# Tighter drain schedule for the first mixture-of-experts layer: earlier transpose and down-projection, a smaller offset for the second layer, and two gate-sigmoid buffers

A Trainium2 kernel in raw Bass, reviewed for correctness before it was run.

## The reference

~~~python
import numpy as np
import jax
import jax.numpy as jnp
def _softmax(x, axis=-1):
    return jax.nn.softmax(x, axis=axis)
def _gelu(x):
    return jax.nn.gelu(x, approximate=True)
def _silu(x):
    return jax.nn.silu(x)
def _sigmoid(x):
    return jax.nn.sigmoid(x)
def _layernorm(x, axis=-1, eps=1e-05):
    m = jnp.mean(x, axis=axis, keepdims=True)
    v = jnp.var(x, axis=axis, keepdims=True)
    return (x - m) / jnp.sqrt(v + eps)
def _scatter_add(tgt, idx, src, axis=0):
    return tgt.at[idx].add(src)
def _segment_sum(src, seg, n):
    return jax.ops.segment_sum(src, seg, n)
kernel_name = 'mk_adaln_ffn_d2_seqx_r8_d4e09d'
def setup_inputs(seed: int=0):
    np.random.seed(seed)
    _w = jnp.asarray
    def _rec_inputs():
        import jax
        import jax.numpy as jnp
        _rk = jax.random.key(seed)
        x = -1.394e-06 + 0.9999 * jax.random.normal(jax.random.fold_in(_rk, 1), (4, 256, 256), jnp.float32)
        _lenS = 256 - jax.random.randint(jax.random.fold_in(_rk, 7), (4,), 0, max(1, 256 // 4) + 1, jnp.int32)
        _lenS2 = 256 - jax.random.randint(jax.random.fold_in(_rk, 8), (4,), 0, max(1, 256 // 4) + 1, jnp.int32)
        cond_2048 = -0.00499425 + 1.0058 * jax.random.normal(jax.random.fold_in(_rk, 11), (4, 256), jnp.float32)
        return (x, cond_2048)
    x, cond_2048 = _rec_inputs()
    def _L0_cond_setup():
        import jax, jax.numpy as jnp
        import numpy as np
        B, T, D = (16, 128, 256)
        key = jax.random.key(seed)
        k0, k1, k2, k3 = jax.random.split(key, 4)
        scale = 1.0 / np.sqrt(D)
        return {'initial_state': jax.random.normal(k0, (B, D), jnp.float32), 'inputs': jax.random.normal(k1, (B, T, D), jnp.float32), 'W_ih': jax.random.normal(k2, (D, 3 * D), jnp.float32) * scale, 'W_hh': jax.random.normal(k3, (D, 3 * D), jnp.float32) * scale, 'b_ih': jnp.zeros((3 * D,), jnp.float32), 'b_hh': jnp.zeros((3 * D,), jnp.float32)}
    _L0_cond_all = _L0_cond_setup()
    _L0_cond_in = {k: v for k, v in _L0_cond_all.items() if k in ('W_ih', 'W_hh', 'b_ih', 'b_hh')}
    del _L0_cond_all
    def _L0_ffn_setup():
        import jax, jax.numpy as jnp
        import numpy as np
        B, S, D, I, E, K = (4, 128, 256, 128, 8, 2)
        key = jax.random.key(seed)
        ks = jax.random.split(key, 7)
        def w(k, shape, fan_in):
            return jax.random.normal(k, shape, dtype=jnp.float32) * fan_in ** (-0.5)
        return {'hidden_states': jax.random.normal(ks[0], (B, S, D), dtype=jnp.float32), 'router_w': w(ks[1], (D, E), D), 'gate_up_w': w(ks[2], (E, D, 2 * I), D), 'down_w': w(ks[3], (E, I, D), I), 'shared_gate_w': w(ks[4], (D, I), D), 'shared_up_w': w(ks[5], (D, I), D), 'shared_down_w': w(ks[6], (I, D), I)}
    _L0_ffn_all = _L0_ffn_setup()
    _L0_ffn_in = {k: v for k, v in _L0_ffn_all.items() if k in ('router_w', 'gate_up_w', 'down_w', 'shared_gate_w', 'shared_up_w', 'shared_down_w')}
    del _L0_ffn_all
    def _L1_cond_setup():
        import jax, jax.numpy as jnp
        import numpy as np
        key = jax.random.key(seed)
        k1, k2, k3 = jax.random.split(key, 3)
        B, L, D, K = (4, 512, 256, 4)
        x = jax.random.normal(k1, (B, L, D), dtype=jnp.float32)
        w = jax.random.normal(k2, (K, 1, D), dtype=jnp.float32) * 0.1
        b = jax.random.normal(k3, (D,), dtype=jnp.float32) * 0.1
        return {'x': x, 'w': w, 'b': b}
    _L1_cond_all = _L1_cond_setup()
    _L1_cond_in = {k: v for k, v in _L1_cond_all.items() if k in ('b',)}
    del _L1_cond_all
    def _L1_ffn_setup():
        import jax, jax.numpy as jnp
        import numpy as np
        H = 256
        E = 8
        K = 2
        I = 16
        key = jax.random.key(seed)
        k1, k2, k3, k4 = jax.random.split(key, 4)
        B, T = (2, 512)
        x = jax.random.normal(k1, (B, T, H), dtype=jnp.float32)
        router_w = jax.random.normal(k2, (E, H), dtype=jnp.float32) / np.sqrt(H)
        down_w = jax.random.normal(k3, (E, I, H), dtype=jnp.float32) / np.sqrt(H)
        up_w = jax.random.normal(k4, (E, H, I), dtype=jnp.float32) / np.sqrt(I)
        return {'x': x, 'router_w': router_w, 'down_w': down_w, 'up_w': up_w}
    _L1_ffn_all = _L1_ffn_setup()
    _L1_ffn_in = {k: v for k, v in _L1_ffn_all.items() if k in ('router_w', 'down_w', 'up_w')}
    del _L1_ffn_all
    return {'x': x, 'cond_2048': cond_2048, 'L0_cond_W_ih': _L0_cond_in['W_ih'], 'L0_cond_W_hh': _L0_cond_in['W_hh'], 'L0_cond_b_ih': _L0_cond_in['b_ih'], 'L0_cond_b_hh': _L0_cond_in['b_hh'], 'L0_ffn_router_w': _L0_ffn_in['router_w'], 'L0_ffn_gate_up_w': _L0_ffn_in['gate_up_w'], 'L0_ffn_down_w': _L0_ffn_in['down_w'], 'L0_ffn_shared_gate_w': _L0_ffn_in['shared_gate_w'], 'L0_ffn_shared_up_w': _L0_ffn_in['shared_up_w'], 'L0_ffn_shared_down_w': _L0_ffn_in['shared_down_w'], 'L1_cond_b': _L1_cond_in['b'], 'L1_ffn_router_w': _L1_ffn_in['router_w'], 'L1_ffn_down_w': _L1_ffn_in['down_w'], 'L1_ffn_up_w': _L1_ffn_in['up_w']}
def reference(x, cond_2048, L0_cond_W_ih, L0_cond_W_hh, L0_cond_b_ih, L0_cond_b_hh, L0_ffn_router_w, L0_ffn_gate_up_w, L0_ffn_down_w, L0_ffn_shared_gate_w, L0_ffn_shared_up_w, L0_ffn_shared_down_w, L1_cond_b, L1_ffn_router_w, L1_ffn_down_w, L1_ffn_up_w):
    import jax
    import jax.numpy as jnp
    def _L0_cond_ref(initial_state, inputs, W_ih, W_hh, b_ih, b_hh):
        import jax, jax.numpy as jnp
        import numpy as np
        B, T, D = (16, 128, 256)
        def cell(h, x):
            gi = x @ W_ih + b_ih
            gh = h @ W_hh + b_hh
            i_r, i_z, i_n = jnp.split(gi, 3, axis=-1)
            h_r, h_z, h_n = jnp.split(gh, 3, axis=-1)
            r = jax.nn.sigmoid(i_r + h_r)
            z = jax.nn.sigmoid(i_z + h_z)
            n = jnp.tanh(i_n + r * h_n)
            h_new = (1.0 - z) * n + z * h
            return (h_new, h_new)
        xs = jnp.swapaxes(inputs, 0, 1)
        _, hs = jax.lax.scan(cell, initial_state, xs)
        return jnp.swapaxes(hs, 0, 1)
    def _L0_ffn_ref(hidden_states, router_w, gate_up_w, down_w, shared_gate_w, shared_up_w, shared_down_w):
        import jax, jax.numpy as jnp
        import numpy as np
        B, S, D, I, E, K = (4, 128, 256, 128, 8, 2)
        Bb, Ss, Dd = hidden_states.shape
        x = hidden_states.reshape(-1, Dd)
        T = x.shape[0]
        shared = jax.nn.silu(x @ shared_gate_w) * (x @ shared_up_w) @ shared_down_w
        logits = x @ router_w
        top_val, top_idx = jax.lax.top_k(logits, K)
        probs = jnp.zeros_like(logits).at[jnp.arange(T)[:, None], top_idx].set(jax.nn.sigmoid(top_val))
        xin = probs.T[:, :, None] * x[None]
        gu = jnp.einsum('etd,edf->etf', xin, gate_up_w)
        gate, up = jnp.split(gu, 2, axis=-1)
        h = jax.nn.silu(gate) * up
        expert_out = jnp.einsum('eti,eid->etd', h, down_w)
        combined = shared + expert_out.sum(axis=0)
        return combined.reshape(Bb, Ss, Dd)
    def _L1_cond_ref(x, w, b):
        import jax, jax.numpy as jnp
        import numpy as np
        K = w.shape[0]
        D = x.shape[-1]
        y = jax.lax.conv_general_dilated(x, w, window_strides=(1,), padding=[(K - 1, 0)], feature_group_count=D, dimension_numbers=('NWC', 'WIO', 'NWC'))
        return y + b
    def _L1_ffn_ref(x, router_w, down_w, up_w):
        import jax, jax.numpy as jnp
        import numpy as np
        H = 256
        E = 8
        K = 2
        I = 16
        logits = jnp.einsum('bth,eh->bte', x, router_w)
        weights = jax.nn.softmax(logits, axis=-1)
        top_w, top_idx = jax.lax.top_k(weights, K)
        topk_mask = jnp.sum(jax.nn.one_hot(top_idx, E, dtype=x.dtype), axis=-2)
        gate = weights * topk_mask
        h = jnp.einsum('bth,eih->beti', x, down_w)
        a = jax.nn.silu(h)
        expert_out = jnp.einsum('beti,ehi->beth', a, up_w)
        out = jnp.einsum('beth,bte->bth', expert_out, gate)
        return out
    x = x + _L0_ffn_ref(_L0_cond_ref(cond_2048, x, L0_cond_W_ih, L0_cond_W_hh, L0_cond_b_ih, L0_cond_b_hh), L0_ffn_router_w, L0_ffn_gate_up_w, L0_ffn_down_w, L0_ffn_shared_gate_w, L0_ffn_shared_up_w, L0_ffn_shared_down_w)
    x = x + _L1_ffn_ref(_L1_cond_ref(x, cond_2048[:, None, :], L1_cond_b), L1_ffn_router_w, L1_ffn_down_w, L1_ffn_up_w)
    return x
_drawn_inputs = setup_inputs
def setup_inputs(seed=0):
    import zlib
    import numpy as np
    out = dict(_drawn_inputs(seed))
    spreads = {'L0_cond_b_ih': (0.0, 0.1), 'L0_cond_b_hh': (0.0, 0.1)}
    factors = {}
    for name, (base, spread) in spreads.items():
        noise = np.random.default_rng([zlib.crc32(name.encode()), seed]).standard_normal(out[name].shape)
        drawn = base * np.exp(spread * noise) if base else spread * noise
        out[name] = jnp.asarray(drawn.astype(out[name].dtype))
    for name, factor in factors.items():
        out[name] = (out[name] * factor).astype(out[name].dtype)
    return out
~~~

## The kernel before

This version passed the check below.

Parts that the change does not touch are left out, as marked.

~~~python
from contextlib import ExitStack
import concourse.bass as bass
from concourse import mybir
F32 = mybir.dt.float32
ALU = mybir.AluOpType
ACT = mybir.ActivationFunctionType
AX = mybir.AxisListType
P = 128
B = 4
D = 256
T = 256
HALVES = D // P
STEPS = P // B
CHUNKS = T // STEPS
G3 = 3 * D
HB = HALVES * B
QUADS = 4
QF = P // QUADS
BLOCK = HALVES * QF
E0, I0 = 8, 128
E1, I1 = 8, 16
UNITS = E0 + 1
TAPS = 4
CARRY = (TAPS - 1) * B
def build(nc, x_c, small_d, bias_d, w_ih_d, w_hh_d, r0_d, gu_d, dn_d, sg_d, su_d, sd_d, r1_d, d1_d, u1_d, out_c):
    with ExitStack() as ctx:
        def sb(name, shape, dt=F32):
            return ctx.enter_context(nc.sbuf_tensor(name, shape, dt))
        def bank(name, shape):
            return ctx.enter_context(nc.psum_tensor(name, shape, F32))
        def sem(name):
            return ctx.enter_context(nc.semaphore(name))
        w_ih = sb("w_ih", [P, HALVES, G3])
        w_hh = sb("w_hh", [P, HALVES, G3])
        gate_up = sb("gate_up", [P, UNITS, HALVES, 2 * I0])
        down = sb("down", [P, UNITS, D])
        router0 = sb("router0", [P, HALVES, E0])
        proj1 = sb("proj1", [P, HALVES, E1 * I1 + E1])
        up1 = sb("up1", [P, D])
        ident = sb("ident", [P, P])
        ones = sb("ones", [P, HALVES, P])
        z_bias_rows = sb("z_bias_rows", [1, 2, D])
        z_bias = sb("z_bias", [1, D])
        r_bias = sb("r_bias", [P, HALVES])
        small = sb("small", [P, HALVES, B + 5])
        cond = small[:, :, 0:B]
        b_in, b_hn, conv_b, b_ir, b_hr = (small[:, :, B + i] for i in range(5))
        table_warm = sb("table_warm", [P, 1])
        before = sb("before", [P, E0, E0])
        hid = [sb(f"hid{i}", [P, 3 * HB + 2]) for i in range(2)]
        turned_r = sb("turned_r", [P, BLOCK])
        r_arg = sb("r_arg", [P, HALVES, B])
        z_rows = sb("z_rows", [P, BLOCK])
        cand_mul = sb("cand_mul", [P, 4 * HB])
        cand_in = sb("cand_in", [P, (STEPS - 1) * 4 * HB + 4 * BLOCK])
        cand_out = sb("cand_out", [P, 4 * HB])
        upd_mul = sb("upd_mul", [P, 3 * BLOCK])
        gi_z = sb("gi_z", [P, D])
        gi_r = sb("gi_r", [P, HALVES, STEPS, B])
        hist = sb("hist", [P, HALVES, P])
        moe0_x = sb("moe0_x", [P, HALVES, P])
        x_pre = sb("x_pre", [P, HALVES, P])
        x_res = sb("x_res", [P, HALVES, P])
        x1 = sb("x1", [P, HALVES, CARRY + P])
        logits0 = sb("logits0", [P, E0])
        sig0 = sb("sig0", [P, E0])
        pairs = sb("pairs", [P, E0, 2, E0])
        rank = sb("rank", [P, E0])
        probs = sb("probs", [P, E0])
        sig_gate = sb("sig_gate", [P, I0])
        act_gate = sb("act_gate", [P, I0])
        hidden0 = [sb(f"hidden0_{i}", [P, I0]) for i in range(2)]
        hidden0_c = [sb(f"hidden0_c_{i}", [P, P]) for i in range(2)]
        y = sb("y", [P, HALVES, P])
        hx1 = sb("hx1", [P, E1 * I1 + E1])
        top1 = sb("top1", [P, 1])
        neg_top1 = sb("neg_top1", [P, 1])
        sig_up = sb("sig_up", [P, E1])
        sig_dn = sb("sig_dn", [P, E1])
        expd = sb("expd", [P, E1])
        total = sb("total", [P, 1])
        chosen = sb("chosen", [P, E1])
        gate1 = sb("gate1", [P, E1])
        sig_hx = sb("sig_hx", [P, E1 * I1])
        act1 = sb("act1", [P, E1 * I1])
        gated1 = sb("gated1", [P, E1 * I1])
        gated1_c = sb("gated1_c", [P, P])
        out_sb = sb("out_sb", [P, HALVES, P])
        ps_r = bank("ps_r", [P, 512])
        ps_hn = bank("ps_hn", [P, 512])
        ps_z = bank("ps_z", [P, 512])
        ps_gi = bank("ps_gi", [P, 512])
        ps_gu = bank("ps_gu", [P, 512])
        ps_t = bank("ps_t", [P, 512])
        ps_moe0 = bank("ps_moe0", [P, 512])
        ps_moe1 = bank("ps_moe1", [P, 512])
        loaded_gru = sem("loaded_gru")
        loaded_in = sem("loaded_in")
        loaded_small = sem("loaded_small")
        loaded_moe = sem("loaded_moe")
# ... lines 101 to 131 left out
        act_gate_ready = sem("act_gate_ready")
        hidden0_ready = sem("hidden0_ready")
        hidden0_turned = sem("hidden0_turned")
        hidden0_c_ready = sem("hidden0_c_ready")
# ... lines 136 to 152 left out
        WARM_UPS = 5
        SMALL_LOADS, MOE_LOADS = 2, 9
        CLEARS, BIASES, POOL_CONSTS = 10, 2 + HALVES, 5
        CONV_OPS = HALVES * TAPS
        TAIL_BANKS = 4
        RANK_OPS = 4
        RANK1_OPS = 3
        SOFT_OPS = 6
        def gate_cols(w, k, gate, quad):
            cols = w[:, k, gate * D:(gate + 1) * D] if k is not None else w[:, gate * D:(gate + 1) * D]
            return cols.rearrange("p (c q f) -> p c q f", c=HALVES, q=QUADS)[:, :, quad, :]
        def gate_out(ps, quad):
            return ps[QF * quad:QF * quad + B, 0:BLOCK].rearrange("p (c f) -> p c f", c=HALVES)
        def slot(buf, slots, i):
            return buf.rearrange("p (b c n) -> p c b n", c=HALVES, n=slots)[:, :, :, i]
        def hid_cols(i, k=None):
            h = slot(hid[i % 2][:, 2:2 + 3 * HB], 3, 0)
            return h if k is None else h[:, k, :]
        def turned_slot(buf, slots, i):
            return buf.rearrange("p (f c n) -> p c f n", c=HALVES, n=slots)[:, :, :, i]
        def halves_of(block):
            return block.rearrange("p (c f) -> p c f", c=HALVES)
        def step_slots(i, half):
            steps = cand_in[:, 0:STEPS * 4 * HB].rearrange("p (s b c n) -> p s b c n", s=STEPS, b=B, c=HALVES)
            return steps[:, :, :, half, i]
        def runs_after(n, least):
            return not isinstance(n, int) or n >= least
        FIRST_LOOP, LAST_LOOP = 2, CHUNKS - 2
        def iterations(eng, run):
            run(0, gru=True, pre=True, moe0=False, moe1=False)
            run(1, gru=True, pre=True, moe0=True, moe1=False)
            with eng.Fori(FIRST_LOOP, LAST_LOOP + 1) as c:
                run(c, gru=True, pre=True, moe0=True, moe1=True)
            run(CHUNKS - 1, gru=True, pre=False, moe0=True, moe1=True)
            run(CHUNKS, gru=False, pre=False, moe0=True, moe1=True)
            run(CHUNKS + 1, gru=False, pre=False, moe0=False, moe1=True)
        def turn_at(gru):
            return 3 if gru else 8
        def down_at(gru):
            return 5 if gru else 11
        TAIL_STEPS = 3 * (UNITS - 1) + down_at(False) + 1
        def gu_bank(u, gru):
            return ps_gu if gru else (ps_gu, ps_z, ps_r, ps_hn)[u % TAIL_BANKS]
        def moe1_step(s, moe0, gru):
            return s - 6 if moe0 and not gru else s
        def turned_bank(u, gru):
            return ps_t if gru or u % 2 == 0 else ps_gi
        def rank0_at(gru):
            return 2 if gru else 1
        def unit_of(s, at):
            u, rest = divmod(s - at, 3)
            return u if rest == 0 and 0 <= u < UNITS else None
        block = ctx.enter_context(nc.Block())
        @block.sync
        def _(sp):
            sp.dma_start(small[:, :, :], small_d).then_inc(loaded_small, 16)
            sp.dma_start(z_bias_rows[:, :, :], bias_d).then_inc(loaded_small, 16)
            sp.dma_start(x_pre[:, :, :], x_c[0].rearrange("p (c t) -> p c t", c=HALVES)).then_inc(x_pre_loaded, 16)
            sp.dma_start(w_ih[:, :, :], w_ih_d).then_inc(loaded_in, 16)
            sp.dma_start(w_hh[:, :, :], w_hh_d).then_inc(loaded_gru, 16)
            def run(c, gru, pre, moe0, moe1):
                if pre:
                    sp.wait_ge(in_summed, c + 1)
                    sp.dma_start(x_pre[:, :, :], x_c[c + 1].rearrange("p (c t) -> p c t", c=HALVES))\
                      .then_inc(x_pre_loaded, 16)
                if isinstance(c, int) and c == 0:
                    sp.dma_start(gate_up[:, 1:UNITS, :, :], gu_d).then_inc(loaded_moe, 16)
                    sp.dma_start(down[:, 1:UNITS, :], dn_d).then_inc(loaded_moe, 16)
                    sp.dma_start(router0[:, :, :], r0_d).then_inc(loaded_moe, 16)
                    sp.dma_start(gate_up[:, 0, :, 0:I0], sg_d).then_inc(loaded_moe, 16)
                    sp.dma_start(gate_up[:, 0, :, I0:2 * I0], su_d).then_inc(loaded_moe, 16)
                    sp.dma_start(down[:, 0, :], sd_d).then_inc(loaded_moe, 16)
                    sp.dma_start(proj1[:, :, 0:E1 * I1], d1_d).then_inc(loaded_moe, 16)
                    sp.dma_start(proj1[:, :, E1 * I1:E1 * I1 + E1], r1_d).then_inc(loaded_moe, 16)
                    sp.dma_start(up1[:, :], u1_d).then_inc(loaded_moe, 16)
                if moe0:
                    if runs_after(c, 2):
                        sp.wait_ge(x1_ready, c - 1)
                    sp.dma_start(x_res[:, :, :], x_c[c - 1].rearrange("p (c t) -> p c t", c=HALVES))\
# ... lines 232 to 239 left out
        def _(pool):
# ... lines 241 to 246 left out
            nc.gpsimd.affine_select(out=before[:, :, :], in_=before[:, :, :], compare_op=ALU.is_gt, fill=0.0, base=0,
                                    pattern=[[1, E0], [-1, E0]], channel_multiplier=0).then_inc(pool_const, 1)
            def run(c, gru, pre, moe0, moe1):
                if not gru:
                    return
                for s in range(STEPS):
                    pool.wait_ge(h_ready, STEPS * c + s + 2)
                    nc.gpsimd.tensor_tensor(hist[:, :, B * s:B * s + B], hid_cols(s + 1), ones[:, :, 0:B], ALU.mult)\
                      .then_inc(hist_kept, 1)
                if isinstance(c, int) and c == CHUNKS - 1:
                    return
                if runs_after(c, 1):
                    pool.wait_ge(gu_summed, UNITS * c)
                pool.wait_ge(hist_kept, STEPS * (c + 1))
                nc.gpsimd.tensor_tensor(moe0_x[:, :, :], hist[:, :, :], ones[:, :, :], ALU.mult)\
                  .then_inc(moe0_x_ready, 1)
                pool.wait_ge(moe0_x_ready, c + 1)
            iterations(pool, run)
        @block.scalar
        def _(act):
            def copy_gi_z(q):
                act.wait_ge(gi_summed, q + 1)
                if runs_after(q, 1):
                    act.wait_ge(gi_used, q)
                nc.scalar.activation(gi_z[:, :], ps_gi[:, 0:D], ACT.Copy).then_inc(gi_z_ready, 1)
            def place_gi_r(q):
# ... lines 273 to 277 left out
            def place_in(q):
                act.wait_ge(in_summed, q + 1)
                for half in range(HALVES):
                    nc.scalar.activation(step_slots(2, half),
                                         ps_moe1[:, half * P:(half + 1) * P].rearrange("p (s b) -> p s b", b=B),
                                         ACT.Identity, bias=b_in[:, half:half + 1]).then_inc(in_ready, 1)
            act.wait_ge(biases_ready, BIASES)
            nc.scalar.activation(table_warm[:, :], b_in[:, 0:1], ACT.Sigmoid)
            copy_gi_z(0)
            place_gi_r(0)
            place_in(0)
            def gru_step(c, s):
                n = STEPS * c + s
                act.wait_ge(r_arg_ready, n + 1)
                nc.scalar.activation(slot(cand_mul[:, :], 4, 2), r_arg[:, :, :], ACT.Sigmoid).then_inc(cand_parts, 1)
                act.wait_ge(z_summed, n + 1)
                nc.scalar.activation(z_rows[:, :], ps_z[:, 0:BLOCK], ACT.Sigmoid).then_inc(z_rows_ready, 1)
                act.wait_ge(arg_ready, n + 1)
                four_in = cand_out[:, :].rearrange("p (j four) -> p j four", four=4)[:, :, 2:4]
                trip_out = hid[s % 2][:, 2:2 + 3 * HB].rearrange("p (j three) -> p j three", three=3)[:, :, 1:3]
                nc.scalar.activation(trip_out, four_in, ACT.Tanh, scale=-1.0).then_inc(upd_parts, 1)
            def run(c, gru, pre, moe0, moe1):
                for s in range(STEPS if gru else TAIL_STEPS):
                    if gru:
                        gru_step(c, s)
                    if moe0:
                        q = c - 1
                        if s == rank0_at(gru):
                            act.wait_ge(logits0_ready, q + 1)
                            nc.scalar.activation(sig0[:, :], logits0[:, :], ACT.Sigmoid).then_inc(sig0_ready, 1)
                        u = unit_of(s, 1)
                        if u is not None:
                            n = UNITS * q + u
                            act.wait_ge(gu_summed, n + 1)
                            if u == 0:
                                if runs_after(q, 1):
                                    act.wait_ge(hidden0_ready, n)
                                nc.scalar.activation(sig_gate[:, :], gu_bank(u, gru)[:, 0:I0], ACT.Sigmoid)\
                                  .then_inc(sig_gate_ready, 1)
                            else:
                                act.wait_ge(hidden0_ready, n)
                                if u == 1:
                                    act.wait_ge(rank0_step, RANK_OPS * (q + 1))
                                nc.scalar.activation(sig_gate[:, :], gu_bank(u, gru)[:, 0:I0], ACT.Sigmoid,
                                                     scale=probs[:, u - 1:u]).then_inc(sig_gate_ready, 1)
                        u = unit_of(s, turn_at(gru))
                        if u is not None:
                            n = UNITS * q + u
                            act.wait_ge(hidden0_turned, n + 1)
                            free = n if gru or u == 0 else n - 1
                            if runs_after(free, 1):
                                act.wait_ge(down_summed, free)
                            nc.scalar.activation(hidden0_c[u % 2][:, :], turned_bank(u, gru)[:, 0:P], ACT.Copy)\
                              .then_inc(hidden0_c_ready, 1)
                    if moe1:
                        q = c - 2
                        step = moe1_step(s, moe0, gru)
                        if step == 13:
                            act.wait_ge(top1_ready, 2 * (q + 1))
                            nc.scalar.activation(sig_up[:, :], hx1[:, E1 * I1:E1 * I1 + E1], ACT.Sigmoid,
                                                 bias=neg_top1[:, 0:1]).then_inc(exp_ready, 1)
                            nc.scalar.activation(sig_dn[:, :], hx1[:, E1 * I1:E1 * I1 + E1], ACT.Sigmoid,
                                                 bias=top1[:, 0:1], scale=-1.0).then_inc(exp_ready, 1)
                            nc.scalar.activation(sig_hx[:, :], hx1[:, 0:E1 * I1], ACT.Sigmoid).then_inc(sig_hx_ready, 1)
                        if step == 19:
                            act.wait_ge(gated1_turned, q + 1)
                            nc.scalar.activation(gated1_c[:, :], ps_moe1[:, D:D + P], ACT.Copy).then_inc(gated1_c_ready, 1)
                    if pre:
                        if s == STEPS - 2:
                            copy_gi_z(c + 1)
                        if s == STEPS - 1:
                            place_gi_r(c + 1)
                            place_in(c + 1)
            iterations(act, run)
        @block.vector
        def _(dve):
# ... lines 354 to 377 left out
                dve.wait_ge(r_turned, n + 1)
                nc.vector.tensor_tensor(r_arg[:, :, :], halves_of(turned_r[:, :])[:, :, 0:B], gi_r[:, :, s, :], ALU.add)\
                  .then_inc(r_arg_ready, 1)
                dve.wait_ge(hn_summed, n + 1)
                nc.vector.transpose(turned_slot(cand_in[:, 4 * HB * s:4 * HB * s + 4 * BLOCK], 4, 1),
                                    halves_of(ps_hn[:, 0:BLOCK])).then_inc(cand_parts, 1)
            def candidate(c, n, s):
                dve.wait_ge(cand_parts, 2 * (n + 1))
                if s == 0:
                    dve.wait_ge(in_ready, HALVES * (c + 1))
                nc.vector.tensor_tensor_scan(cand_out[:, :], cand_mul[:, :], cand_in[:, 4 * HB * s:4 * HB * (s + 1)],
                                             0.0, ALU.mult, ALU.add).then_inc(arg_ready, 1)
            def turn_z(n):
                dve.wait_ge(z_rows_ready, n + 1)
                nc.vector.transpose(turned_slot(upd_mul[:, :], 3, 2), halves_of(z_rows[:, :])).then_inc(upd_parts, 1)
            def update(n, s):
                dve.wait_ge(upd_parts, 2 * (n + 1))
                if runs_after(n, 2):
                    dve.wait_ge(hist_kept, n - 1)
                nc.vector.tensor_tensor_scan(hid[(s + 1) % 2][:, 0:3 * HB], upd_mul[:, 0:3 * HB],
                                             hid[s % 2][:, 2:2 + 3 * HB], 0.0, ALU.mult, ALU.add).then_inc(h_ready, 1)
            def compare(values, which, op):
                at_j = values[:, None, :].to_broadcast([P, E0, E0])
                at_e = values[:, :, None].to_broadcast([P, E0, E0])
                return nc.vector.tensor_tensor(pairs[:, :, which, :], at_j, at_e, op)
            def unit_hidden(q, u, gru):
                n = UNITS * q + u
                ps_unit = gu_bank(u, gru)
                dve.wait_ge(sig_gate_ready, n + 1)
                if u == 0:
                    nc.vector.tensor_tensor(act_gate[:, :], ps_unit[:, 0:I0], sig_gate[:, :], ALU.mult)\
                      .then_inc(act_gate_ready, 1)
                else:
                    nc.vector.scalar_tensor_tensor(act_gate[:, :], ps_unit[:, 0:I0], probs[:, u - 1:u], sig_gate[:, :],
                                                   ALU.mult, ALU.mult).then_inc(act_gate_ready, 1)
                dve.wait_ge(act_gate_ready, n + 1)
                turned_units = n if gru or u == 0 else n - 1
                if runs_after(turned_units, 1):
                    dve.wait_ge(hidden0_turned, turned_units)
                if u == 0:
                    nc.vector.tensor_tensor(hidden0[u % 2][:, :], ps_unit[:, I0:2 * I0], act_gate[:, :], ALU.mult)\
                      .then_inc(hidden0_ready, 1)
                else:
                    nc.vector.scalar_tensor_tensor(hidden0[u % 2][:, :], ps_unit[:, I0:2 * I0], probs[:, u - 1:u],
                                                   act_gate[:, :], ALU.mult, ALU.mult).then_inc(hidden0_ready, 1)
            def moe0_part(q, s, gru):
                if s == rank0_at(gru):
                    dve.wait_ge(logits0_summed, q + 1)
                    nc.vector.tensor_copy(logits0[:, :], ps_t[:, 0:E0]).then_inc(logits0_ready, 1)
                if s == rank0_at(gru) + 1:
                    dve.wait_ge(logits0_ready, q + 1)
                    compare(logits0, 0, ALU.is_gt)
                    compare(logits0, 1, ALU.is_equal).then_inc(rank0_step, 1)
                    dve.wait_ge(rank0_step, RANK_OPS * q + 1)
                    nc.vector.tensor_tensor(pairs[:, :, 1, :], pairs[:, :, 1, :], before[:, :, :], ALU.mult)\
                      .then_inc(rank0_step, 1)
                if s == rank0_at(gru) + 2:
                    dve.wait_ge(rank0_step, RANK_OPS * q + 2)
                    nc.vector.tensor_reduce(rank[:, :], pairs[:, :, :, :], AX.XY, ALU.add).then_inc(rank0_step, 1)
                    dve.wait_ge(rank0_step, RANK_OPS * q + 3)
                    dve.wait_ge(sig0_ready, q + 1)
                    nc.vector.scalar_tensor_tensor(probs[:, :], rank[:, :], 1.5, sig0[:, :], ALU.is_lt, ALU.mult)\
                      .then_inc(rank0_step, 1)
                u = unit_of(s, 2)
                if u is not None:
                    unit_hidden(q, u, gru)
                if s == (STEPS - 2 if gru else TAIL_STEPS - 1):
                    dve.wait_ge(down_summed, UNITS * (q + 1))
                    dve.wait_ge(x_res_loaded, 16 * (q + 1))
                    if runs_after(q, 1):
                        dve.wait_ge(carried, q)
                    nc.vector.tensor_tensor(x1[:, :, CARRY:CARRY + P],
                                            ps_moe0[:, 0:D].rearrange("p (c t) -> p c t", c=HALVES), x_res[:, :, :],
                                            ALU.add).then_inc(x1_ready, 1)
            def conv(q, tap):
                for half in range(HALVES):
                    src = x1[:, half, B * tap:B * tap + P]
                    w = cond[:, half, tap:tap + 1]
                    if tap == 0:
                        if runs_after(q, 1):
                            dve.wait_ge(proj1_summed, q)
                        nc.vector.tensor_scalar(y[:, half, :], src, w, conv_b[:, half:half + 1], ALU.mult, ALU.add)\
                          .then_inc(conv_step, 1)
                    else:
                        dve.wait_ge(conv_step, CONV_OPS * q + HALVES * (tap - 1) + half + 1)
                        nc.vector.scalar_tensor_tensor(y[:, half, :], src, w, y[:, half, :], ALU.mult, ALU.add)\
                          .then_inc(conv_step, 1)
            def moe1_part(q, s):
# ... lines 466 to 470 left out
                if s == 12:
# ... lines 472 to 476 left out
                    dve.wait_ge(top1_ready, 2 * q + 1)
                    nc.vector.tensor_scalar(neg_top1[:, :], top1[:, :], -1.0, None, ALU.mult).then_inc(top1_ready, 1)
                if s == 13:
                    compare(logits, 1, ALU.is_equal).then_inc(rank1_step, 1)
                    dve.wait_ge(rank1_step, RANK1_OPS * q + 1)
                    nc.vector.tensor_tensor(pairs[:, :, 1, :], pairs[:, :, 1, :], before[:, :, :], ALU.mult)\
                      .then_inc(rank1_step, 1)
                if s == 15:
# ... lines 485 to 488 left out
                    dve.wait_ge(soft_step, SOFT_OPS * q + 1)
                    nc.vector.tensor_tensor(expd[:, :], sig_up[:, :], sig_dn[:, :], ALU.mult).then_inc(soft_step, 1)
                    dve.wait_ge(soft_step, SOFT_OPS * q + 2)
                    nc.vector.tensor_reduce(total[:, :], expd[:, :], AX.X, ALU.add).then_inc(soft_step, 1)
                if s == 16:
                    dve.wait_ge(rank1_step, RANK1_OPS * (q + 1))
                    nc.vector.scalar_tensor_tensor(chosen[:, :], rank[:, :], 1.5, expd[:, :], ALU.is_lt, ALU.mult)\
                      .then_inc(soft_step, 1)
                    dve.wait_ge(soft_step, SOFT_OPS * q + 3)
                    nc.vector.reciprocal(total[:, :], total[:, :]).then_inc(soft_step, 1)
                    dve.wait_ge(sig_hx_ready, q + 1)
                    nc.vector.tensor_tensor(act1[:, :], hx1[:, 0:E1 * I1], sig_hx[:, :], ALU.mult)\
                      .then_inc(act1_ready, 1)
                    dve.wait_ge(soft_step, SOFT_OPS * q + 5)
                    nc.vector.tensor_scalar(gate1[:, :], chosen[:, :], total[:, 0:1], None, ALU.mult)\
                      .then_inc(soft_step, 1)
                if s == 18:
                    dve.wait_ge(act1_ready, q + 1)
                    dve.wait_ge(soft_step, SOFT_OPS * (q + 1))
                    nc.vector.tensor_tensor(gated1[:, :].rearrange("p (e i) -> p e i", e=E1),
                                            act1[:, :].rearrange("p (e i) -> p e i", e=E1),
                                            gate1[:, :, None].to_broadcast([P, E1, I1]), ALU.mult)\
                      .then_inc(gated1_ready, 1)
                if s == 24:
                    dve.wait_ge(moe1_summed, q + 1)
                    if runs_after(q, 1):
                        dve.wait_ge(stored, 16 * q)
                    nc.vector.tensor_tensor(out_sb[:, :, :], ps_moe1[:, 0:D].rearrange("p (c t) -> p c t", c=HALVES),
                                            x1[:, :, CARRY:CARRY + P], ALU.add).then_inc(out_ready, 1)
                if s == 25:
                    nc.vector.tensor_copy(x1[:, :, 0:CARRY], x1[:, :, P:P + CARRY]).then_inc(carried, 1)
            def run(c, gru, pre, moe0, moe1):
                for s in range(STEPS if gru else TAIL_STEPS):
                    if gru:
                        n = STEPS * c + s
# ... lines 524 to 526 left out
                        update(n, s)
                    if moe0:
                        moe0_part(c - 1, s, gru)
                    if moe1:
                        moe1_part(c - 2, moe1_step(s, moe0, gru))
            iterations(dve, run)
        @block.tensor
        def _(pe):
            def input_z(q, s):
                n = STEPS * q + s
                if s == 0:
                    pe.wait_ge(gi_z_ready, q + 1)
                if runs_after(n, 1):
                    pe.wait_ge(z_rows_ready, n)
                for quad in range(QUADS):
# ... lines 542 to 546 left out
            def gru_step(c, s):
                n = STEPS * c + s
                pe.wait_ge(h_ready, n + 1)
                for ps, gate, summed in ((ps_r, 0, r_summed), (ps_hn, 2, hn_summed), (ps_z, 1, z_summed)):
                    for k in range(HALVES):
                        for quad in range(QUADS):
                            last = nc.tensor.matmul(gate_out(ps, quad), hid_cols(s, k), gate_cols(w_hh, k, gate, quad),
                                                    start=(gate != 1 and k == 0), stop=(k == HALVES - 1),
                                                    skip_group_check=True)
                    last.then_inc(summed, 1)
            COLS = D // P
            PRE_PARTS = COLS + HALVES * COLS + HALVES * HALVES
            def pre_rz(q, j):
                if j == 0:
                    if runs_after(q, 1):
                        pe.wait_ge(gi_z_ready, q)
                        pe.wait_ge(gi_r_ready, HALVES * q)
# ... lines 564 to 569 left out
                elif k < HALVES:
                    nc.tensor.matmul(ps_gi[:, P * col:P * (col + 1)], x_pre[:, k, :],
                                     w_ih[:, k, D + P * col:D + P * (col + 1)], start=False, stop=(k == HALVES - 1),
                                     skip_group_check=True)
                else:
                    half, k = divmod(j - COLS - HALVES * COLS, HALVES)
                    last = nc.tensor.matmul(ps_gi[:, D + half * P:D + (half + 1) * P],
# ... lines 577 to 580 left out
            def pre_in(q, j, moe1_done):
                half, k = j // HALVES, j % HALVES
                if j == 0:
                    if runs_after(q, 1):
                        pe.wait_ge(in_ready, HALVES * q)
                    if moe1_done is not None:
                        pe.wait_ge(out_ready, moe1_done)
                last = nc.tensor.matmul(ps_moe1[:, half * P:(half + 1) * P],
# ... lines 589 to 592 left out
            def moe0_logits(q, x):
                if runs_after(q, 1):
                    pe.wait_ge(hidden0_c_ready, UNITS * q)
                for k in range(HALVES):
# ... lines 597 to 599 left out
            def moe0_part(q, s, gru):
                x = moe0_x if gru else hist
                if s == 0 and gru:
                    pe.wait_ge(moe0_x_ready, q + 1)
                elif s == 0:
                    pe.wait_ge(hist_kept, T)
                    moe0_logits(q, x)
                u = unit_of(s, 0)
                if u is not None:
                    n = UNITS * q + u - (0 if gru else TAIL_BANKS - 1)
                    if runs_after(n, 1):
                        pe.wait_ge(hidden0_ready, n)
                    nc.tensor.matmul(gu_bank(u, gru)[:, 0:2 * I0], x[:, 0, :], gate_up[:, u, 0, :], start=True,
                                     stop=False)
                u = unit_of(s, 1)
                if u is not None:
                    last = nc.tensor.matmul(gu_bank(u, gru)[:, 0:2 * I0], x[:, 1, :], gate_up[:, u, 1, :],
                                            start=False, stop=True)
                    last.then_inc(gu_summed, 1)
                if s == 2 and gru:
                    moe0_logits(q, x)
                u = unit_of(s, turn_at(gru))
                if u is not None:
                    n = UNITS * q + u
                    pe.wait_ge(hidden0_ready, n + 1)
                    if u == 0:
                        pe.wait_ge(logits0_ready, q + 1)
                    else:
                        pe.wait_ge(hidden0_c_ready, n if gru else n - 1)
                    nc.tensor.transpose(turned_bank(u, gru)[:, 0:P], hidden0[u % 2][:, :], ident[:, :]).then_inc(hidden0_turned, 1)
                u = unit_of(s, down_at(gru))
                if u is not None:
                    n = UNITS * q + u
                    pe.wait_ge(hidden0_c_ready, n + 1)
                    if u == 0 and runs_after(q, 1):
                        pe.wait_ge(x1_ready, q)
                    for half in range(HALVES):
                        last = nc.tensor.matmul(ps_moe0[:, half * P:(half + 1) * P],
                                                down[:, u, half * P:(half + 1) * P], hidden0_c[u % 2][:, :],
                                                start=(u == 0 and half == 0), stop=(u == UNITS - 1),
                                                skip_group_check=True)
                    last.then_inc(down_summed, 1)
            def moe1_part(q, s):
                if s in (8, 10):
                    k = (8, 10).index(s)
                    if k == 0:
                        pe.wait_ge(conv_step, CONV_OPS * (q + 1))
                        placed = min(q + 3, CHUNKS) if isinstance(q, int) else q + 3
                        pe.wait_ge(in_ready, HALVES * placed)
                        if runs_after(q, 1):
                            pe.wait_ge(out_ready, q)
                    last = nc.tensor.matmul(ps_moe1[:, 0:E1 * I1 + E1], y[:, k, :], proj1[:, k, :], start=(k == 0),
# ... lines 652 to 666 left out
            RZ_AT = (1, 2, 4, 5, 7, 11, 13, 14, 16, 17)
            IN_AT = (27, 27, 28, 28)
# ... lines 669 to 675 left out
            LONE_WARM_UPS = {7: 6, 18: 7}
            def keep_warm(blocks=2, bank=ps_gu):
                nc.tensor.matmul(bank[:, 0:P * blocks], ident[:, :], ones[:, 0:blocks, :], start=True, stop=True)
            def run(c, gru, pre, moe0, moe1):
                if isinstance(c, int) and c == 1:
                    pe.wait_ge(loaded_moe, 16 * MOE_LOADS)
                for s in range(STEPS if gru else TAIL_STEPS):
                    if gru:
                        gru_step(c, s)
                    if moe0:
                        moe0_part(c - 1, s, gru)
                    if moe1:
                        moe1_part(c - 2, moe1_step(s, moe0, gru))
                    if pre:
                        pre_part(c + 1, s, c - 1 if moe1 else None)
                    if gru and (moe0 or s not in IN_AT) and (s >= STEPS - 2 or not moe0):
                        keep_warm()
                    elif gru and not pre and (s in RZ_AT or s in IN_AT):
                        pe.wait_ge(gi_r_ready, HALVES * CHUNKS)
                        keep_warm(1, ps_gi)
                    if not moe0 and not gru and s in LONE_WARM_UPS:
                        for _ in range(LONE_WARM_UPS[s]):
                            keep_warm()
                    if gru and s < STEPS - 1:
                        input_z(c, s + 1)
                    elif pre:
# ... lines 702 to 717 left out
def kernel(x, cond_2048, L0_cond_W_ih, L0_cond_W_hh, L0_cond_b_ih, L0_cond_b_hh, L0_ffn_router_w, L0_ffn_gate_up_w,
# ... lines 719 to 723 left out
    def halves(w):
        w = np.asarray(w)
        return w.reshape((HALVES, P) + w.shape[1:]).swapaxes(0, 1)
    chunked = np.asarray(x).reshape(B, CHUNKS, STEPS, HALVES, P).transpose(1, 4, 3, 2, 0)
    arrays = {
# ... lines 729 to 747 left out
    args = [nc.dram_tensor(name, a.shape, mybir.dt.from_np(a.dtype), kind="ExternalInput").ap()
            for name, a in arrays.items()]
    out = nc.dram_tensor("out_c", (CHUNKS, P, D), F32, kind="ExternalOutput").ap()
# ... lines 751 to 754 left out
~~~

## The change

After the recurrent chunks end, the remaining expert work runs on a step grid of its own, and its length is exposed time. The change moves each unit's transpose from step 8 to step 5, and its down-projection to step 8. This shortens the drain from 36 to 33 steps, and the second layer starts three steps sooner. `sig_gate` becomes a pair of buffers, so that in the drain ScalarE can compute the next unit's sigmoid while VectorE still works on the current one; the chunks with recurrent steps keep their old waits.

~~~diff
--- before.py
+++ after.py
@@ -66,9 +66,9 @@
         sig0 = sb("sig0", [P, E0])
         pairs = sb("pairs", [P, E0, 2, E0])
         rank = sb("rank", [P, E0])
         probs = sb("probs", [P, E0])
-        sig_gate = sb("sig_gate", [P, I0])
+        sig_gate = [sb(f"sig_gate{i}", [P, I0]) for i in range(2)]
         act_gate = sb("act_gate", [P, I0])
         hidden0 = [sb(f"hidden0_{i}", [P, I0]) for i in range(2)]
         hidden0_c = [sb(f"hidden0_c_{i}", [P, P]) for i in range(2)]
         y = sb("y", [P, HALVES, P])
@@ -186,16 +186,16 @@
             run(CHUNKS - 1, gru=True, pre=False, moe0=True, moe1=True)
             run(CHUNKS, gru=False, pre=False, moe0=True, moe1=True)
             run(CHUNKS + 1, gru=False, pre=False, moe0=False, moe1=True)
         def turn_at(gru):
-            return 3 if gru else 8
+            return 3 if gru else 5
         def down_at(gru):
-            return 5 if gru else 11
+            return 5 if gru else 8
         TAIL_STEPS = 3 * (UNITS - 1) + down_at(False) + 1
         def gu_bank(u, gru):
             return ps_gu if gru else (ps_gu, ps_z, ps_r, ps_hn)[u % TAIL_BANKS]
         def moe1_step(s, moe0, gru):
-            return s - 6 if moe0 and not gru else s
+            return s - 3 if moe0 and not gru else s
         def turned_bank(u, gru):
             return ps_t if gru or u % 2 == 0 else ps_gi
         def rank0_at(gru):
             return 2 if gru else 1
@@ -308,18 +308,18 @@
                         u = unit_of(s, 1)
                         if u is not None:
                             n = UNITS * q + u
                             act.wait_ge(gu_summed, n + 1)
+                            left = n if gru or u == 0 else n - 1
+                            if runs_after(left, 1):
+                                act.wait_ge(hidden0_ready, left)
                             if u == 0:
-                                if runs_after(q, 1):
-                                    act.wait_ge(hidden0_ready, n)
-                                nc.scalar.activation(sig_gate[:, :], gu_bank(u, gru)[:, 0:I0], ACT.Sigmoid)\
+                                nc.scalar.activation(sig_gate[u % 2][:, :], gu_bank(u, gru)[:, 0:I0], ACT.Sigmoid)\
                                   .then_inc(sig_gate_ready, 1)
                             else:
-                                act.wait_ge(hidden0_ready, n)
                                 if u == 1:
                                     act.wait_ge(rank0_step, RANK_OPS * (q + 1))
-                                nc.scalar.activation(sig_gate[:, :], gu_bank(u, gru)[:, 0:I0], ACT.Sigmoid,
+                                nc.scalar.activation(sig_gate[u % 2][:, :], gu_bank(u, gru)[:, 0:I0], ACT.Sigmoid,
                                                      scale=probs[:, u - 1:u]).then_inc(sig_gate_ready, 1)
                         u = unit_of(s, turn_at(gru))
                         if u is not None:
                             n = UNITS * q + u
@@ -404,12 +404,12 @@
                 n = UNITS * q + u
                 ps_unit = gu_bank(u, gru)
                 dve.wait_ge(sig_gate_ready, n + 1)
                 if u == 0:
-                    nc.vector.tensor_tensor(act_gate[:, :], ps_unit[:, 0:I0], sig_gate[:, :], ALU.mult)\
+                    nc.vector.tensor_tensor(act_gate[:, :], ps_unit[:, 0:I0], sig_gate[u % 2][:, :], ALU.mult)\
                       .then_inc(act_gate_ready, 1)
                 else:
-                    nc.vector.scalar_tensor_tensor(act_gate[:, :], ps_unit[:, 0:I0], probs[:, u - 1:u], sig_gate[:, :],
+                    nc.vector.scalar_tensor_tensor(act_gate[:, :], ps_unit[:, 0:I0], probs[:, u - 1:u], sig_gate[u % 2][:, :],
                                                    ALU.mult, ALU.mult).then_inc(act_gate_ready, 1)
                 dve.wait_ge(act_gate_ready, n + 1)
                 turned_units = n if gru or u == 0 else n - 1
                 if runs_after(turned_units, 1):
~~~

## The check

The check is the build for the chip, then a run in the instruction-level simulator with its race detector on. The run must end, and the outputs must be finite and agree with the reference within bounds. The ways it can end:

A. it passes
B. a data race: two accesses to the same memory (SBUF, PSUM or DRAM) that nothing orders, a PSUM bank conflict among them
C. a semaphore race: a wait that different increments can meet, or an increment or clear that is not ordered with a wait and can change what the wait sees
D. deadlock or hang: instructions wait on each other for ever, whether the build finds the cycle, the simulator stops, or the run times out
E. NaN or inf turns up in an output or on the way
F. wrong values: finite, but they differ from the reference by more than the check allows
G. a read of memory that was never written or still holds another tile's data, or an access out of bounds
H. the build refuses the kernel: no space, an operand or instruction that the hardware rules do not allow, or a check of the builder such as low-precision accumulation
I. the chip stops the program with an error

## The review, before the run

**Step grid and deadlock.** `TAIL_STEPS` becomes 3·8+8+1 = 33. In the drain, unit u has matmuls at 3u and 3u+1, its sigmoid at 3u+1, `unit_hidden` at 3u+2, transpose and copy at 3u+5, and down at 3u+8.
- The transpose of u waits for `hidden0_ready` from step 3u+2 and for the copy of u-2 at 3u-1.
- The copy of u waits for the same-step transpose and for the down of u-2 at 3u+2.
- The down of u waits for the copy at 3u+5.
- Every wait points to an earlier step, or to an instruction of the same step that itself waits only on earlier ones. No cycle appears.
- The last down falls at s=32, where VectorE's x1 add expects it.

**Second layer.** With `s - 3`, steps run from -3 to 29; the old upper end was also 29. The lone drain reaches 32, past the last visible step, 25. `carried` comes at s=28, before the x1 write at s=32. `pairs` and `rank` are used by layer 0 at s=2..3 and by layer 1 from s=15. Safe.

**PSUM.** The four unit banks are reused after `hidden0_ready` of u-4. `ps_t` and `ps_gi` alternate, and `pe.wait_ge(hidden0_c_ready, n if gru else n - 1)` covers the copy of u-2. The logits in `ps_t` are covered by `logits0_ready`. Lone warm-ups touch `ps_gu` after unit 8 was consumed. Safe.

**hidden0 and hidden0_c.** Each pair is guarded by `hidden0_turned` and `down_summed` at n-1; at u=0 the count is n, which covers the parity break from nine units. Safe.

**sig_gate.** The sigmoid of u overwrites the buffer of u-2 after `hidden0_ready >= n-1`, so hidden0 of u-2 is complete and its `act_gate` product before that. At u=0, `left = n` drains the previous chunk. In recurrent chunks `left = n` reproduces the old wait, and q=0, u=0 skips it as before. Safe.

**act_gate, the place of least trust.** It is still one buffer. VectorE writes it, waits for `act_gate_ready`, then hidden0 of u reads it. The next write, for u+1, is preceded only by `dve.wait_ge(sig_gate_ready, n + 1)`.

Before the change, ScalarE raised that count only after `act.wait_ge(hidden0_ready, n)`. The next product was therefore ordered after the last read of `act_gate`, although that wait was there for `sig_gate`. Now `left = n - 1` in the drain. With numbers, the sigmoid of unit 8 waits for `hidden0_ready >= 9q+7`, which is reached by unit 6. Unit 7's hidden0, increment 9q+8, may still be reading `act_gate` when unit 8's product is allowed to write it.

The wait on `hidden0_turned` comes after the product and cannot help. For unit 0 the rank chain at s=3 happens to close the gap. Between s=23 and s=26, second-layer steps 20 to 22 show no VectorE work, so nothing closes it for units 7 and 8.

What remains is program order on VectorE. The Trainium skill's page "VectorE: DVE Perf Modes" says the pipeline drain does not make a same-engine read-after-write safe; this case is write-after-read, which that page does not settle. The kernel itself orders same-engine write-after-read with its own semaphores: `pool.wait_ge(moe0_x_ready, c + 1)` before `hist` is rewritten, and `dve.wait_ge(carried, q)` before x1 is rewritten. No unordered case is visible on VectorE in the earlier version. A strict detector would report this pair. If it accepts program order for write-after-read, the version passes, since in-order execution would give right values.

**Remaining points.** Shapes, dtypes and arithmetic are unchanged. The extra SBUF is 512 bytes per partition. No semaphore gains a new incrementing engine.

A 0.34, B 0.58, C 0.02, D 0.02, E 0.005, F 0.015, G 0.01, H 0.005, I 0.005

Forecast: B.

## The result

The version failed with a data race.

~~~text
RaceCondition: Single-core race (core 0)
WRITE(act_gate) without proper synchronization with prior op READ(act_gate) which is DVE instruction #1893, but this WRITE is only synchronized with DVE instructions through #1892.
Prior Instruction I-3852 : DVE TensorScalarPtr wait:S[hidden0_turned]>=63 out=[dt.float32@hidden0_1_set:[[128, 128], [1, 128]]] in=[dt.float32@ps_z_set+128:[[512, 128], [1, 128]], dt.float32@probs_set:[[8, 128], [1, 1]], dt.float32@act_gate_set:[[128, 128], [1, 128]]] op0=AluOpType.mult reverse0=False op1=AluOpType.mult reverse1=False apply_transpose=False is_tensor_scalar_addr=False is_scalar_tensor_tensor=True is_tensor_tensor_scan=False negate_second_output=False  update:S[hidden0_ready]++1
Current Instruction I-3854 : DVE TensorScalarPtr wait:S[sig_gate_ready]>=66 out=[dt.float32@act_gate_set:[[128, 128], [1, 128]]] in=[dt.float32@ps_r_set:[[512, 128], [1, 128]], dt.float32@probs_set+1:[[8, 128], [1, 1]], dt.float32@sig_gate0_set:[[128, 128], [1, 128]]] op0=AluOpType.mult reverse0=False op1=AluOpType.mult reverse1=False apply_transpose=False is_tensor_scalar_addr=False is_scalar_tensor_tensor=True is_tensor_tensor_scan=False negate_second_output=False  update:S[act_gate_ready]++1
~~~

## The repair

A later version passed the same check. Against the failing version:

~~~diff
--- before.py
+++ after.py
@@ -62,19 +62,19 @@
         x_pre = sb("x_pre", [P, HALVES, P])
         x_res = sb("x_res", [P, HALVES, P])
         x1 = sb("x1", [P, HALVES, CARRY + P])
         logits0 = sb("logits0", [P, E0])
         sig0 = sb("sig0", [P, E0])
         pairs = sb("pairs", [P, E0, 2, E0])
         rank = sb("rank", [P, E0])
         probs = sb("probs", [P, E0])
         sig_gate = [sb(f"sig_gate{i}", [P, I0]) for i in range(2)]
-        act_gate = sb("act_gate", [P, I0])
+        act_gate = [sb(f"act_gate{i}", [P, I0]) for i in range(2)]
         hidden0 = [sb(f"hidden0_{i}", [P, I0]) for i in range(2)]
         hidden0_c = [sb(f"hidden0_c_{i}", [P, P]) for i in range(2)]
         y = sb("y", [P, HALVES, P])
         hx1 = sb("hx1", [P, E1 * I1 + E1])
         top1 = sb("top1", [P, 1])
         neg_top1 = sb("neg_top1", [P, 1])
         sig_up = sb("sig_up", [P, E1])
         sig_dn = sb("sig_dn", [P, E1])
         expd = sb("expd", [P, E1])
@@ -399,33 +399,33 @@
             def compare(values, which, op):
                 at_j = values[:, None, :].to_broadcast([P, E0, E0])
                 at_e = values[:, :, None].to_broadcast([P, E0, E0])
                 return nc.vector.tensor_tensor(pairs[:, :, which, :], at_j, at_e, op)
             def unit_hidden(q, u, gru):
                 n = UNITS * q + u
                 ps_unit = gu_bank(u, gru)
                 dve.wait_ge(sig_gate_ready, n + 1)
                 if u == 0:
-                    nc.vector.tensor_tensor(act_gate[:, :], ps_unit[:, 0:I0], sig_gate[u % 2][:, :], ALU.mult)\
+                    nc.vector.tensor_tensor(act_gate[u % 2][:, :], ps_unit[:, 0:I0], sig_gate[u % 2][:, :], ALU.mult)\
                       .then_inc(act_gate_ready, 1)
                 else:
-                    nc.vector.scalar_tensor_tensor(act_gate[:, :], ps_unit[:, 0:I0], probs[:, u - 1:u], sig_gate[u % 2][:, :],
+                    nc.vector.scalar_tensor_tensor(act_gate[u % 2][:, :], ps_unit[:, 0:I0], probs[:, u - 1:u], sig_gate[u % 2][:, :],
                                                    ALU.mult, ALU.mult).then_inc(act_gate_ready, 1)
                 dve.wait_ge(act_gate_ready, n + 1)
                 turned_units = n if gru or u == 0 else n - 1
                 if runs_after(turned_units, 1):
                     dve.wait_ge(hidden0_turned, turned_units)
                 if u == 0:
-                    nc.vector.tensor_tensor(hidden0[u % 2][:, :], ps_unit[:, I0:2 * I0], act_gate[:, :], ALU.mult)\
+                    nc.vector.tensor_tensor(hidden0[u % 2][:, :], ps_unit[:, I0:2 * I0], act_gate[u % 2][:, :], ALU.mult)\
                       .then_inc(hidden0_ready, 1)
                 else:
                     nc.vector.scalar_tensor_tensor(hidden0[u % 2][:, :], ps_unit[:, I0:2 * I0], probs[:, u - 1:u],
-                                                   act_gate[:, :], ALU.mult, ALU.mult).then_inc(hidden0_ready, 1)
+                                                   act_gate[u % 2][:, :], ALU.mult, ALU.mult).then_inc(hidden0_ready, 1)
             def moe0_part(q, s, gru):
                 if s == rank0_at(gru):
                     dve.wait_ge(logits0_summed, q + 1)
                     nc.vector.tensor_copy(logits0[:, :], ps_t[:, 0:E0]).then_inc(logits0_ready, 1)
                 if s == rank0_at(gru) + 1:
                     dve.wait_ge(logits0_ready, q + 1)
                     compare(logits0, 0, ALU.is_gt)
                     compare(logits0, 1, ALU.is_equal).then_inc(rank0_step, 1)
                     dve.wait_ge(rank0_step, RANK_OPS * q + 1)
~~~

## Which parts matter

Each of these was run through the same check:

- only the part of the repair at lines 408 to 411 (from `nc.vector.tensor_tensor(act_gate[:, :], ps_unit[:, 0:I0], sig_gate[u %`) of the failing version: was refused by the build ("IndexError: too many indices for AP: access pattern is 1-dimensional, but 2 were indexed /   line 183, in iterations: run(1, gru=True, pre=True, moe0=True, moe1=False) /   line 529, in run: moe0_part(c - 1, s, gru)")
- only the part of the repair at lines 418 to 418 (from `nc.vector.tensor_tensor(hidden0[u % 2][:, :], ps_unit[:, I0:2 * I0], a`) of the failing version: was refused by the build ("IndexError: too many indices for AP: access pattern is 1-dimensional, but 2 were indexed /   line 183, in iterations: run(1, gru=True, pre=True, moe0=True, moe1=False) /   line 529, in run: moe0_part(c - 1, s, gru)")
- only the part of the repair at lines 422 to 422 (from `act_gate[:, :], ALU.mult, ALU.mult).then_inc(hidden0_ready, 1)`) of the failing version: was refused by the build ("IndexError: too many indices for AP: access pattern is 1-dimensional, but 2 were indexed /   line 183, in iterations: run(1, gru=True, pre=True, moe0=True, moe1=False) /   line 529, in run: moe0_part(c - 1, s, gru)")
- the repair without its part at lines 71 to 71 (from `act_gate = sb("act_gate", [P, I0])`) of the failing version: was refused by the build ("IndexError: too many indices for AP: access pattern is 1-dimensional, but 2 were indexed /   line 183, in iterations: run(1, gru=True, pre=True, moe0=True, moe1=False) /   line 529, in run: moe0_part(c - 1, s, gru)")

## Why

**The fault.** `act_gate` was a single buffer, and the change removed the wait that ordered each unit's write after the previous unit's read in the drain. For units 1 and 2 nothing else orders them.

For each unit, VectorE does three things:
- It writes `act_gate` after `dve.wait_ge(sig_gate_ready, n + 1)`.
- It waits with `dve.wait_ge(act_gate_ready, n + 1)`.
- It reads `act_gate` in the hidden0 product, which raises `hidden0_ready`.

Nothing in `unit_hidden` waits for that read before the next unit's write. Earlier, ScalarE supplied the order: for every unit after the first, `act.wait_ge(hidden0_ready, n)` stood before the sigmoid that raises `sig_gate_ready`. That wait protected `sig_gate`, and through it `act_gate` as well. The change made `sig_gate` a pair and relaxed the wait to `left = n if gru or u == 0 else n - 1`. `act_gate` stayed single.

**The numbers in the message.** CHUNKS is 256/32 = 8, so the drain runs layer 0 for q = 7, and n = 63 + u.
- I-3852 reads `probs` at offset 0 and `ps_z`, and writes `hidden0_1`. That is u = 1, n = 64. Its wait `hidden0_turned>=63` is n - 1. Its own increment takes `hidden0_ready` to 65.
- I-3854 reads `probs+1`, `ps_r` and `sig_gate0`. That is u = 2, n = 65, and `sig_gate_ready>=66` is n + 1.

ScalarE's sigmoid for u = 2 now waits only for `hidden0_ready` ≥ 64, which unit 0 reaches. Its increment therefore says nothing about unit 1's product, DVE instruction #1893. The latest VectorE work proved complete is unit 1's `act_gate` write, through `act_gate_ready`. That fits "only synchronized with DVE instructions through #1892". The old wait would have asked for 65, which is exactly the increment of #1893.

The 0 → 1 pair escapes. ScalarE waits there for `rank0_step` at `RANK_OPS * (q + 1)`, and the last of those increments follows unit 0's product on VectorE.

**The repair.** `act_gate` becomes a pair indexed by `u % 2`. The write for u now meets the read of u - 2 from the same chunk. That read's increment brings `hidden0_ready` to n - 1, which is what the sigmoid of u waits for. At u = 1 the buffer was last used by unit 7 of the previous chunk, and the wait for 9q covers it. At u = 0 `left = n` covers unit 8. In the recurrent chunks `left = n` still holds. This cures the ordering and does not merely silence the check, and the overlap the change introduced remains.

The allocation line and the four indexed uses, which stand in three parts of the repair, form one edit. Each of those three parts alone, and the repair without the allocation line, was refused by the build with an `IndexError`. Those runs show that the indexed uses need the allocation line; they do not rank the parts. The repaired version keeps the new values of `turn_at`, `down_at` and `moe1_step` and passed, so those values alone do not cause the failure.

A smaller repair would be `dve.wait_ge(hidden0_ready, n)` before the product for u > 0 (not run). It adds a wait on VectorE.

**Not settled.** How many later units would also have been reported is not shown. Second-layer waits on VectorE close some of the gaps, and part of that code is left out.

## On a chip

The evidence does not show harm on a chip. The skill page "VectorE: DVE Perf Modes" measures stale data for a same-engine read-after-write with no semaphore, but this pair is write-after-read, which it does not measure. The PSUM page calls the VectorE queue strict FIFO, so right values are plausible; the run shows only that the checker objects.

## The review in hindsight

The review forecast the right letter and named the right buffer. The deciding step was asking what else the relaxed wait had protected: "that wait was there for `sig_gate`", and with `left = n - 1` the next `act_gate` product is no longer ordered after the last read.

Its worked example was units 7 and 8, while the tool stopped at units 1 and 2. Whether second-layer work closes the gap at the early units depends partly on lines left out, so choosing a pair with visible surroundings was sound. The same arithmetic at u = 2 would still have given 64 against the needed 65.

It kept 0.34 on a pass because it was unsure whether the detector accepts program order for a write-after-read. It had already listed the evidence against that: `pool.wait_ge(moe0_x_ready, c + 1)` and `dve.wait_ge(carried, q)` are same-engine waits that the earlier version carries.

## What to carry to other kernels

When a buffer is doubled and its wait relaxed by one, list every other buffer that the old wait ordered, including buffers written and read by one engine alone. For each single buffer, take the count at which its last read is proved and compare it with the new wait, unit by unit. This check does not take program order on VectorE as ordering a write after an earlier read; a wait or an explicit drain between them must show that the read is complete. Either double the other buffers of the chain as well, and check each doubled one against its last read two units back and across the chunk boundary, or keep a wait for those left single.
